# A change to a kernel

A Trainium2 kernel in raw Bass. Each change is traced through the code before it is run; then its result is given, and at the end why.

## The inputs

From the reference program:

~~~python
kernel_name = 'mk_seq_preln_d1_jaxref_r8_11ae5f'
~~~

The reference program's inputs, by name, type and shape:

~~~text
L0_attn_summaries: float32 [2, 1024, 128]
L0_attn_Wq: float32 [128, 128]
L0_attn_bq: float32 [128]
L0_attn_Wk: float32 [128, 128]
L0_attn_bk: float32 [128]
L0_attn_Wv: float32 [128, 128]
L0_attn_bv: float32 [128]
L0_attn_Wo: float32 [128, 128]
L0_attn_bo: float32 [128]
L0_ffn_n1_w: float32 [128]
L0_ffn_n2_w: float32 [128]
L0_ffn_wq: float32 [128, 128]
L0_ffn_wk: float32 [128, 128]
L0_ffn_wv: float32 [128, 128]
L0_ffn_wo: float32 [128, 128]
L0_ffn_qn_w: float32 [8]
L0_ffn_kn_w: float32 [8]
L0_ffn_gate_w: float32 [4, 128]
L0_ffn_e0_up: float32 [256, 128]
L0_ffn_e0_down: float32 [128, 256]
L0_ffn_e1_w1: float32 [256, 128]
L0_ffn_e1_w2: float32 [256, 128]
L0_ffn_e1_down: float32 [128, 256]
L0_ffn_e2_l1: float32 [256, 128]
L0_ffn_e2_l2: float32 [256, 256]
L0_ffn_e2_l3: float32 [256, 256]
L0_ffn_e2_l4: float32 [128, 256]
L0_ffn_e3_down: float32 [128, 128]
L0_ffn_e3_up: float32 [256, 128]
L0_ffn_e3_out: float32 [128, 256]
~~~

## The kernel

This version passes the check below. Parts that the changes do not touch are left out, as marked.

~~~python
from contextlib import ExitStack
import concourse.bass as bass
from concourse import mybir
F32 = mybir.dt.float32
BF16 = mybir.dt.bfloat16
U32 = mybir.dt.uint32
I32 = mybir.dt.int32
ALU = mybir.AluOpType
ACT = mybir.ActivationFunctionType
AX_X = mybir.AxisListType.X
P = 128
B, T, D = 2, 1024, 128
NT = B * T // P
TB = T // P
TOPK = 8
H, HD = 16, 8
HG = 4
NG = B * H // HG
CH = 512
HID = 256
E = 4
ZM = 32
ZW = D - ZM
NEG = -1.0e30
MARK = -3.0e38
FMAX = 3.4028234663852886e38
LN_EPS = 1e-5
RMS_EPS = 1.1920929e-07
ROWS = 48
PADR = 96
MROW = 96
EROWS = MROW + 3
Q_PARTS = (0, 0, 0, 1, 1, 2)
K_PARTS = (0, 1, 2, 0, 1, 0)
NBUF = 3
STACK_DMAS = 16 * 12
LAG = 2
STEPS = 12
EUNITS = 2 * STEPS
DIAGS = 16
W_COLS = {}
_at = 0
for _name, _n in (("Wq", D), ("Wk", D), ("Wv", D), ("Wo", D), ("qkv", 3 * D), ("wo", D), ("gate", E),
                  ("e0_up", HID), ("e1_w1", HID), ("e1_w2", HID), ("e2_l1", HID), ("e3_down", D), ("e3_up", HID)):
    W_COLS[_name] = (_at, _n)
    _at += _n
W_ALL = _at
W_ATT = 4 * D
V_COLS = {}
_at = 0
for _name, _n in (("e0_down", D), ("e1_down", D), ("e2_l2", HID), ("e2_l3", HID), ("e2_l4", D), ("e3_out", D)):
    V_COLS[_name] = (_at, _n)
    _at += _n
V_ALL = _at
def key_block_steps():
    out = []
    for c in range(2):
        for kb in range(4 * c + 4):
            diag = kb >= 4 * c
            out.append((c, kb, (kb - 4 * c) * P if diag else 0, diag))
    return out
def max_units():
    out = []
    for qi in range(TB):
        if qi >= 4:
            out += [(qi, j, 1, 0, CH, False) for j in range(HG)]
        w = P * (qi % 4 + 1)
        n = max(1, min(HG, CH // w)) if w != 3 * P else 1
        out += [(qi, j, n, CH * (qi // 4), w, True) for j in range(0, HG, n)]
    return out
KSTEPS = key_block_steps()
MUNITS = max_units()
MUN = len(MUNITS)
MUN_A = sum(u[0] < 4 for u in MUNITS)
def units_of_step(s):
    cols = [CH - k[2] for k in KSTEPS]
    return range(MUN * sum(cols[:s]) // sum(cols), MUN * sum(cols[:s + 1]) // sum(cols))
def order_of_step(s, more):
    out = [("e", 0), ("e", 1), ("v", None)]
    units = [("m", n) for n in units_of_step(s)] if more else []
    at = [0, 1, 2, 3]
    for i, m in reversed(list(enumerate(units))):
        out.insert(at[i * 4 // len(units)], m)
    return out
STEP_A = next(s for s in range(STEPS) if units_of_step(s).stop >= MUN_A)
MROWS_STEP = STEP_A + 2
BACK0_STEP = 8
BACK1_STEP = 3
LAST_A = NT + 4
LANE = {w: [] for w in range(40)}
for _w, _items in {
    0: [("xT", 2), ("q", 2)], 1: [("k", 2), ("v", 2)], 2: [("xT", 3), ("q", 3)], 3: [("k", 3), ("v", 3)],
    12: [("hT", 0), ("hT", 1), ("qkv", 0), ("qkv", 1)], 13: [("qkv", 2), ("qkv", 3), ("qkv", 4), ("qkv", 5)],
    14: [("qkv", 6), ("qkv", 7)],
    16: [("sp", 0)], 17: [("sp", 1), None, ("sp", 2)], 18: [("sp", 3), ("sp", 4), ("sp", 5)],
    20: [("hT", 2), ("hT", 3), ("qkv", 8), ("qkv", 9), ("qkv", 10), ("qkv", 11)],
    21: [("qkv", 12), ("qkv", 13), ("qkv", 14), ("qkv", 15)],
    24: [("sp", 6)], 25: [("sp", 7), ("sp", 8), ("sp", 9)], 26: [("sp", 10), ("sp", 11)],
}.items():
    LANE[_w] = _items
NORM_SLOT = (11, 19)
SCALE_SLOT = (12, 20)
P2_SLOT = ((14, 21), (14, 21), (15, 23))
HI_SLOT = (15, 15, 23, 23)
Y_SLOT = (19, 26)
FRONT = 27
M0_SLOTS = range(20, 27)
def lane_bank(item):
    kind, n = item
    if kind in ("hT", "qkv", "sp") and n >= {"hT": 2, "qkv": 8, "sp": 3}[kind]:
        return {"hT": n % 2, "qkv": 2 + n % 2, "sp": n % 2}[kind]
    return 7
def lane_before():
    last, out = {7: ("v", 1)}, {}
    for w in sorted(LANE):
        for item in filter(None, LANE[w]):
            b = lane_bank(item)
            out[item] = last.get(b)
            last[b] = item
    return out
LANE_BEFORE = lane_before()
TAIL = ({0: [("aoT", 0)], 1: [("aoT", 1)], 2: [("proj", 0), ("proj", 1)], 3: [("proj", 2), ("proj", 3)],
# ... lines 123 to 128 left out
EB = 5
def tail_bank(item):
    kind, n = item
    first = n < {"aoT": 2, "proj": TB, "xfT": 2, "gate": 1}[kind]
    return 4 + n % 2 if first and kind != "gate" else 5
def tail_before():
    last, out = {}, {}
    for part in TAIL:
        for k in sorted(part):
            for item in part[k]:
                out[item] = last.get(tail_bank(item))
                last[tail_bank(item)] = item
    return out
TAIL_BEFORE = tail_before()
def m0_units(w):
    k, n = w - M0_SLOTS.start, len(M0_SLOTS)
    return range(MUN * k // n, MUN * (k + 1) // n)
def build(nc, x, wts, wts2, cols, rows, out):
    ctx = ExitStack()
    with ctx:
        def sb(name, shape, dt=F32):
            return ctx.enter_context(nc.sbuf_tensor(name, shape, dt))
        def sem(name):
            return ctx.enter_context(nc.semaphore(name))
        ps = ctx.enter_context(nc.psum_tensor("ps", [P, 8, CH], F32))
# ... lines 154 to 167 left out
        STK = 4096
        AR = STK * NBUF + 6144
# ... lines 170 to 176 left out
        pt = ar[:, STK * NBUF:AR].rearrange("p (n j t) -> p n j t", n=3, j=HG)
        hid = ar[:, 0:15 * CH].rearrange("p (n t) -> p n t", n=15)
        qk = sb("qk", [P, 2, 4, 2 * D])
        sq = tmp[:].rearrange("p (n two) d -> p n (two d)", two=2)
        hs = sb("hs", [P, 3, TB * 2 * H])
        nqk = sb("nqk", [P, HD])
        parts = sb("parts", [P, 2, 3, 4, 2 * D], BF16)
        partT = sb("partT", [P, 3, 2, CH], BF16)
        va = sb("va", [P, NG, TB, HG * HD])
        vg = [sb(f"vg{u}", [P, TB, HG, 32]) for u in range(NBUF)]
        ao = sb("ao", [P, TB, B * D])
        avs = sb("avs", [P, 2, CH])
        rec = sb("rec", [P, 2, 4, HG])
        mxa = sb("mxa", [P, 3, HG, 4])
# ... lines 191 to 200 left out
        split = nc.dram_tensor("split", [6, B * D, T], BF16, kind="Internal").ap()
        def W(name, a=0, b=None):
            o, n = W_COLS[name]
            return w[:, o + a:o + (n if b is None else b)]
        def V(name, r, a=0, b=None):
            o, n = V_COLS[name]
            return w2[:, r, o + a:o + (n if b is None else b)]
        x_in = [sem(f"x_in{b}") for b in range(B)]
        wa_in = sem("wa_in")
# ... lines 210 to 268 left out
        vg_ready = sem("vg_ready")
        av_done = sem("av_done")
        avs_ready = sem("avs_ready")
        back_done = sem("back_done")
        norm_step = sem("norm_step")
        aoT_done = sem("aoT_done")
# ... lines 275 to 290 left out
        MOE = []
# ... lines 292 to 306 left out
        NB = len(MOE)
        SLOT = {}
        for name, _, _, hb, _ in MOE:
            SLOT[(name, hb)] = len(SLOT)
        ORDER = {(m[0], m[3]): i for i, m in enumerate(MOE)}
        def norm_x1_rsqrt(b):
            bt = slice(b * TB, (b + 1) * TB)
            return sm[:, 4:6, bt], sm[:, 0:2, bt], sm[:, 6:8, bt]
        def heads_rsqrt():
            return hs[:, 1, :], hs[:, 0, :], hs[:, 2, :]
        @block.sync
        def _(sp):
# ... lines 319 to 321 left out
            def load_stacks(g, u):
                src = split[:, bass.ds(g * 32, 32), :]
                for p in range(6):
                    one = src[Q_PARTS[p]].rearrange("(j d) (c t) -> d c j t", d=HD, c=2)
                    sp.dma_start(qst[u][8 * p:8 * p + 8], one).then_inc(stack_in[u], 16)
                    one = src[3 + K_PARTS[p]].rearrange("(j d) t -> d j t", d=HD)
                    sp.dma_start(kst[u][8 * p:8 * p + 8], one).then_inc(stack_in[u], 16)
            def load_rows(g, u, h):
                sp.wait_ge(m_rows_ready, 2 * g + h + 1)
                sp.dma_start(qst[u][MROW:MROW + 3, h].rearrange("p j (i t) -> p (j i) t", i=4),
                             mxT[0:48, h, :]).then_inc(rows_in[h], 16)
            def run(g, u, more, first=False, last=False):
                if more:
                    if not first:
                        sp.wait_ge(e_scored, g * EUNITS)
                    load_stacks(g + 2, (u + 2) % NBUF)
                load_rows(g, u, 1)
                if not last:
                    load_rows(g + 1, (u + 1) % NBUF, 0)
            for p in range(3):
# ... lines 342 to 358 left out
        def _(pool):
# ... lines 360 to 374 left out
            def zero_pads(u):
                if u == 1:
                    pool.wait_ge(x1_ready, NT)
                pool.memset(ar[:, STK * u:STK * (u + 1)], 0.0).then_inc(pad_zero, 1)
                pool.wait_ge(pad_zero, u + 1)
                pool.memset(kst[u][MROW:MROW + 3], 1.0).then_inc(pads_ready, 1)
                pool.wait_ge(pads_ready, u + 1)
            newton = [0]
            def step(ins):
                newton[0] += 1
                ins.then_inc(newton_step, 1)
                pool.wait_ge(newton_step, newton[0])
            def rsqrt_steps(n, y, val, scratch):
                pool.wait_ge(start_ready, n)
                for i in range(3):
                    step(pool.tensor_tensor(scratch, y, y, ALU.mult))
                    step(pool.tensor_tensor(scratch, scratch, val, ALU.mult))
                    step(pool.tensor_scalar(scratch, scratch, -0.5, 1.5, ALU.mult, ALU.add))
                    last = pool.tensor_tensor(y, y, scratch, ALU.mult)
                    if i < 2:
                        step(last)
                last.then_inc(rsqrt_ready, 1)
# ... lines 397 to 409 left out
            def copy_v(g, u):
                pool.tensor_copy(vg[u][:, :, :, 0:HD],
                                 va[:, bass.ds(g, 1)].rearrange("p o k (j d) -> p (o k) j d", j=HG)).then_inc(vg_ready, 1)
            pool.wait_ge(qkv_read, NT)
            copy_v(0, 0)
            zero_pads(2)
            def run(g, u, first=False, last=False):
                for s, (c, kb, off, diag) in enumerate(KSTEPS):
                    if diag:
                        for jj in range(2):
                            pool.wait_ge(e_exped, g * EUNITS + 2 * s + jj + 1)
                            pool.sem_inc(unit_taken, 1)
                            v = pt[:, s % 3, 2 * jj:2 * jj + 2, off:off + P]
                            pool.affine_select(out=v, in_=v, compare_op=ALU.is_ge, fill=0.0, base=0,
                                               pattern=[[0, 2], [1, P]], channel_multiplier=-1).then_inc(diag_done, 1)
                    if s == 4 and not last:
                        if not first:
                            pool.wait_ge(av_done, (g - 1) * STEPS + 1)
                        copy_v(g + 1, (u + 1) % NBUF)
            run(0, 0, first=True)
# ... lines 430 to 435 left out
        def _(act):
            act.dma_start(w[:, 0:W_ATT], wts[:, 0:W_ATT]).then_inc(wa_in, 16)
            act.dma_start(col[:], cols).then_inc(vec_in, 16)
            act.dma_start(row[:], rows.to_broadcast([P, 2 * D + 2 * HD])).then_inc(vec_in, 16)
            act.dma_start(w[:, W_ATT:W_ALL], wts[:, W_ATT:W_ALL]).then_inc(wf_in, 16)
            act.dma_start(w2[:], wts2.rearrange("(r p) n -> p r n", p=P)).then_inc(wf_in, 16)
            act.wait_ge(vec_in, 32)
            def lane(item):
                kind, n = item
                bank = ps[:, lane_bank(item), :]
                cols_ = slice(n * CH, (n + 1) * CH)
                if kind == "xT":
                    act.wait_ge(tr_done, n + 1)
                    nc.scalar.copy(tT[:, cols_], bank).then_inc(tT_ready, 1)
                elif kind == "q":
                    act.wait_ge(q_done, n + 1)
# ... lines 452 to 455 left out
                elif kind == "qkv":
                    z = n // 4
                    act.wait_ge(qkv_done, n + 1)
                    if n % 4 == 0 and z >= 2:
                        act.wait_ge(lo_ready, z - 1)
                    if n % TB == 0:
                        act.wait_ge(hT_done, 2 * (n // TB) + 2)
                    nc.scalar.copy(qk[:, z % 2, n % 4, :], bank[:, 0:2 * D])
                    nc.scalar.activation(sq[:, n % TB, :], bank[:, 0:2 * D], ACT.Square)
                    nc.scalar.copy(va[:, 4 * (n // TB):4 * (n // TB) + 4, n % TB, :],
                                   bank[:, 2 * D:3 * D].rearrange("p (g d) -> p g d", g=4)).then_inc(qkv_read, 1)
                elif kind == "sp":
                    z, p = n // 3, n % 3
                    act.wait_ge(spT_done, n + 1)
                    if z:
                        act.wait_ge(spT_stored[p], 16 * z)
                    nc.scalar.copy(partT[:, p].rearrange("p s t -> p (s t)"), bank.bitcast(BF16)).then_inc(spT_ready, 1)
                    act.wait_ge(spT_ready, n + 1)
                    b, q = z // 2, z % 2
                    act.dma_start(split.rearrange("(s q) f t -> q f s t", s=2)[p][b * D:(b + 1) * D, :, q * CH:(q + 1) * CH],
                                  partT[:, p]).then_inc(spT_stored[p], 16)
            def row_copy(g, h, first=False):
                act.wait_ge(m_rows_done, 2 * g + h + 1)
                if not first:
                    act.wait_ge(rows_in[h], 16 * g)
                nc.scalar.copy(mxT[0:48, h, :], ps[0:48, 7, 0:64].bitcast(BF16)).then_inc(m_rows_ready, 1)
            for c in range(2):
                act.wait_ge(tr_done, c + 1)
                nc.scalar.copy(tT[:, c * CH:(c + 1) * CH], ps[:, c, :]).then_inc(tT_ready, 1)
            for c in range(2):
                act.wait_ge(q_done, c + 1)
                nc.scalar.activation(qT[:, c * CH:(c + 1) * CH], ps[:, 2 + c, :], ACT.Identity,
                                     bias=col[:, 0:1]).then_inc(q_ready, 1)
            for t in range(FRONT):
# ... lines 490 to 492 left out
                if 3 <= t < NT + 3:
                    n = t - 3
                    act.wait_ge(av_a, n + 1)
                    if n >= 2:
                        act.wait_ge(wo_done, n - 1)
                    nc.scalar.copy(aT[:, n % 2, :], ps[:, 6, 0:P]).then_inc(aT_ready, 1)
                if lanes[1]:
                    lane(lanes[1])
                if t < NT:
                    wdt = P * (t % TB + 1)
                    act.wait_ge(chosen, t + 1)
                    if t >= 2:
                        act.wait_ge(psel_ready, t - 1)
                    nc.scalar.activation(prob[:, t % 2, 0:wdt], ps[:, 2 * (t % 2):2 * (t % 2) + 2, :].rearrange("p a b -> p (a b)")[:, 0:wdt],
                                         ACT.Exp, bias=negm[:, t:t + 1], scale=float(D) ** -0.5).then_inc(exped, 1)
                if 2 <= t < NT + 2:
                    n = t - 2
                    wdt = P * (n % TB + 1)
                    act.wait_ge(pT_done, n + 1)
                    if n >= 2:
                        act.wait_ge(av_a, n - 1)
                    nc.scalar.copy(pselT[:, n % 2, 0:wdt], ps[:, 4:6, :].rearrange("p a b -> p (a b)")[:, 0:wdt]).then_inc(pT_ready, 1)
                for item in lanes[2:]:
                    if item:
                        lane(item)
                if t in M0_SLOTS and MUN_A + 4 in m0_units(t):
                    row_copy(0, 0, first=True)
                if t in Y_SLOT:
                    b = Y_SLOT.index(t)
                    act.wait_ge(y_scale_ready, b + 1)
                    for n in range(b * TB, (b + 1) * TB):
                        nc.scalar.activation(ys[:, n, :], xs[:, n, :], ACT.Identity, bias=sm[:, 3, n:n + 1],
                                             scale=sm[:, 4, n:n + 1]).then_inc(y_ready, 1)
                for z in range(4):
                    if t == HI_SLOT[z]:
                        act.wait_ge(qk_normed, z + 1)
                        if z >= 2:
                            act.wait_ge(spT_done, 3 * (z - 1))
                        nc.scalar.copy(parts[:, z % 2, 0], qk[:, z % 2]).then_inc(hi_ready, 1)
                    if t == HI_SLOT[z] + 1:
                        act.wait_ge(r1_ready, z + 1)
                        nc.scalar.copy(parts[:, z % 2, 1], qk[:, z % 2]).then_inc(mid_ready, 1)
            def run(g, first=False, last=False):
                for s, (c, kb, off, diag) in enumerate(KSTEPS):
                    for jj in range(2):
                        act.wait_ge(e_scored, g * EUNITS + 2 * s + jj + 1)
                        if jj == 0 and not (first and s < 3):
                            act.wait_ge(av_done, g * STEPS + s - 2)
                        nc.scalar.activation(pt[:, s % 3, 2 * jj:2 * jj + 2, off:CH], ps[:, 2 * jj:2 * jj + 2, off:CH],
                                             ACT.Exp, scale=float(HD) ** -0.5).then_inc(e_exped, 1)
                    if s == 1:
                        row_copy(g, 1, first)
                    if s == MROWS_STEP and not last:
                        row_copy(g + 1, 0)
                    if last:
                        for item in TAIL[0].get(s, ()):
                            tail(item)
            def tail(item):
                kind, n = item
                bank = ps[:, tail_bank(item), :]
                if kind == "aoT":
                    act.wait_ge(aoT_done, n + 1)
                    nc.scalar.copy(tT[:, n * CH:(n + 1) * CH], bank).then_inc(aoT_ready, 1)
                elif kind == "xfT":
                    act.wait_ge(xfT_done, n + 1)
                    nc.scalar.activation(tT[:, n * CH:(n + 1) * CH], bank, ACT.Copy, scale=col[:, 3:4]).then_inc(xfT_ready, 1)
                elif kind == "gate":
                    act.wait_ge(gmax_ready, n + 1)
                    bt = slice(n * TB, (n + 1) * TB)
                    nc.scalar.activation(gl[:, 2, bt], gl[:, 1, bt], ACT.Exp).then_inc(gate_exp, 1)
            run(0, first=True)
            with act.Fori(0, 2) as i:
                for k in (1, 2, 3):
                    run(3 * i + k)
            run(7, last=True)
            for c in range(4):
                for i, (name, wn, nr, hb, src) in enumerate(MOE):
                    n = c * NB + i
                    for item in TAIL[1].get(n, ()):
                        tail(item)
                    act.wait_ge(hb_done, n + 1)
                    if c and i == 0:
                        act.wait_ge(down_done, 4 * c)
                    o = hid[:, SLOT[(name, hb)], :]
                    bank = ps[:, n % EB, :]
                    if name == "z1":
                        nc.scalar.activation(o, bank, ACT.Tanh, scale=0.5).then_inc(hb_read, 1)
                    elif name == "z2":
                        nc.scalar.copy(o, bank).then_inc(hb_read, 1)
                    else:
                        nc.scalar.activation(o, bank, ACT.Gelu).then_inc(hb_read, 1)
        @block.vector
        def _(dve):
            v = nc.vector
            count = [0]
            def link(ins):
                count[0] += 1
                ins.then_inc(vstep, 1)
                dve.wait_ge(vstep, count[0])
            def rsqrt(y, val, scratch):
                link(v.tensor_scalar(y.bitcast(U32), val.bitcast(U32), 1, None, ALU.logical_shift_right))
                link(v.tensor_scalar(y.bitcast(I32), y.bitcast(I32), -1.0, float(0x5f3759df), ALU.mult, ALU.add))
                for _ in range(3):
                    link(v.tensor_tensor(scratch, y, y, ALU.mult))
                    link(v.scalar_tensor_tensor(out=scratch, in0=scratch, scalar=-0.5, in1=val, op0=ALU.mult, op1=ALU.mult))
                    link(v.scalar_tensor_tensor(out=y, in0=scratch, scalar=1.5, in1=y, op0=ALU.add, op1=ALU.mult))
            def rsqrt_start(y, val, scratch):
                link(v.tensor_scalar(y.bitcast(U32), val.bitcast(U32), 1, None, ALU.logical_shift_right))
                v.tensor_scalar(y.bitcast(I32), y.bitcast(I32), -1.0, float(0x5f3759df), ALU.mult, ALU.add).then_inc(start_ready, 1)
            def stats(src, tiles):
                for t in tiles:
                    last = v.bn_stats(st[:, t, :], src[:, t, :])
                link(last)
                for t in tiles:
                    last = v.bn_aggr(mv[:, t, :], st[:, t, :])
                link(last)
# ... lines 609 to 618 left out
            def take_k(c, bank):
                dve.wait_ge(k_done, c + 1)
                v.tensor_scalar(kT[:, c * CH:(c + 1) * CH], ps[:, bank, :], col[:, 1:2], None, ALU.add).then_inc(k_ready, 1)
            def take_v(c, bank):
                dve.wait_ge(v_done, c + 1)
                v.tensor_tensor(vv[:, 4 * c:4 * c + 4, :], ps[:, bank, :].rearrange("p (t d) -> p t d", t=4),
                                row[:, 0:D].unsqueeze(1).to_broadcast([P, 4, D]), ALU.add).then_inc(v_ready, 1)
            for c in range(2):
                take_k(c, 4 + c)
                take_v(c, 6 + c)
            dve.wait_ge(xn_ready, NT)
            link(v.tensor_tensor(xs[:], xs[:], row[:, D:2 * D].unsqueeze(1).to_broadcast([P, NT, D]), ALU.add))
            def reduce_unit(g, n, first=False):
                qi, j, nh, k0, wdt, diag = MUNITS[n]
                if n == 0 and not first:
                    dve.wait_ge(max_step, 8 * g - 3)
                dve.wait_ge(m_scored, g * MUN + n + 1)
                which = 0 if qi < 4 else (2 if diag else 1)
                v.tensor_reduce(mxa[:, which, j:j + nh, qi % 4], ps[:, 4 + n % 2, 0:nh * wdt].rearrange("p (j k) -> p j k", j=nh),
                                AX_X, ALU.max).then_inc(m_reduced, 1)
            def split_maxima(g, h, first=False):
                a = mxa[:, 0 if h == 0 else 1].rearrange("p j i -> p (j i)")
                b = mxa[:, 0 if h == 0 else 2].rearrange("p j i -> p (j i)")
                base = (2 * g + h) * 4
                dve.wait_ge(m_reduced, g * MUN + (MUN_A if h == 0 else MUN))
                if not (first and h == 0):
                    dve.wait_ge(m_parts, 2 * g + h)
                v.tensor_tensor(mxm[:, 0], a, b, ALU.max).then_inc(max_step, 1)
                dve.wait_ge(max_step, base + 1)
                if not first:
                    dve.wait_ge(m_rows_done, 2 * g + h - 1)
                v.tensor_scalar(mxp[:, h, 0], mxm[:, 0], -1.0, None, ALU.mult).then_inc(max_step, 1)
                dve.wait_ge(max_step, base + 2)
                v.scalar_tensor_tensor(out=mxm[:, 1], in0=mxm[:, 0], scalar=-1.0, in1=mxp[:, h, 0],
                                       op0=ALU.mult, op1=ALU.subtract).then_inc(max_step, 1)
                dve.wait_ge(max_step, base + 3)
                v.tensor_copy(mxp[:, h, 1], mxm[:, 1]).then_inc(max_step, 1)
                dve.wait_ge(max_step, base + 4)
                v.tensor_tensor(mxp[:, h, 2], mxm[:, 1], mxp[:, h, 1], ALU.subtract).then_inc(m_parts, 1)
            def take_sums(g, c, first=False):
                dve.wait_ge(av_done, g * STEPS + (4 if c == 0 else STEPS))
                if not first:
                    dve.wait_ge(back_done, 2 * g + c)
                v.tensor_copy(avs[:, c, :], ps[:, 6, :]).then_inc(avs_ready, 1)
            def normalise(g, c, first=False):
                dve.wait_ge(back_done, 2 * g + c + 1)
                t4 = ps[:, 7, :].rearrange("p (i j d) -> p i j d", i=4, j=HG)
                if not first:
                    dve.wait_ge(turned, 2 * g + c)
                v.reciprocal(rec[:, c], t4[:, :, :, HD]).then_inc(norm_step, 1)
                dve.wait_ge(norm_step, 2 * g + c + 1)
                o = ao[:, 4 * c:4 * c + 4, bass.ds(g * HG * HD, HG * HD)].rearrange("p i (j d) -> p i j d", j=HG)
                v.tensor_tensor(o, t4[:, :, :, 0:HD], rec[:, c].unsqueeze(3).to_broadcast([P, 4, HG, HD]), ALU.mult).then_inc(turned, 1)
            def add_projection(t):
                if t == 0:
                    dve.wait_ge(y_ready, NT)
                dve.wait_ge(proj_done, t + 1)
                v.tensor_tensor(ys[:, t, ZM:D], ys[:, t, ZM:D], ps[:, tail_bank(("proj", t)), 0:ZW], ALU.add).then_inc(x2_ready, 1)
            def norm_x2(b):
                tiles = range(b * TB, (b + 1) * TB)
                bt = slice(b * TB, (b + 1) * TB)
                dve.wait_ge(x2_ready, (b + 1) * TB)
                stats(ys, tiles)
                link(v.tensor_tensor(sm[:, 2, bt], mv[:, bt, 0], mv[:, bt, 0], ALU.mult))
                link(v.tensor_tensor(sm[:, 2, bt], sm[:, 2, bt], mv[:, bt, 1], ALU.add))
                link(v.tensor_scalar(sm[:, 0, bt], sm[:, 2, bt], RMS_EPS, None, ALU.add))
                rsqrt(sm[:, 4, bt], sm[:, 0, bt], sm[:, 7, bt])
                for t in tiles:
                    v.tensor_scalar(tmp[:, t, :], ys[:, t, :], sm[:, 4, t:t + 1], None, ALU.mult).then_inc(xf_ready, 1)
                link(v.tensor_tensor(xs[:, bt], xs[:, bt], ys[:, bt], ALU.add))
            def gate(b):
                bt = slice(b * TB, (b + 1) * TB)
                raw, logit, num, prb, win, cmp_ = (gl[:, i, bt] for i in range(6))
                top, total, inv = (ga[:, i, bt] for i in range(3))
                dve.wait_ge(gate_done, b + 1)
                link(v.tensor_copy(raw, ps[:, tail_bank(("gate", b)), 0:TB * E].rearrange("p (t e) -> p t e", t=TB)))
                link(v.tensor_tensor(cmp_, raw, raw, ALU.is_equal))
                link(v.memset(logit, 0.0))
                link(v.copy_predicated(logit, cmp_.bitcast(U32), raw))
                link(v.tensor_scalar(logit, logit, FMAX, -FMAX, ALU.min, ALU.max))
                link(v.tensor_reduce(top, logit, AX_X, ALU.max))
                v.tensor_tensor(logit, logit, top.unsqueeze(2).to_broadcast([P, TB, E]), ALU.subtract).then_inc(gmax_ready, 1)
                dve.wait_ge(gate_exp, b + 1)
                link(v.tensor_reduce(total, num, AX_X, ALU.add))
                link(v.reciprocal(inv, total))
                link(v.tensor_tensor(prb, num, inv.unsqueeze(2).to_broadcast([P, TB, E]), ALU.mult))
                link(v.memset(win, 0.0))
                for a in range(E):
                    for o in range(a + 1, E):
                        link(v.tensor_tensor(cmp_[:, :, 0], prb[:, :, a], prb[:, :, o], ALU.is_ge))
                        v.tensor_tensor(win[:, :, a], win[:, :, a], cmp_[:, :, 0], ALU.add)
                        link(v.scalar_tensor_tensor(out=win[:, :, o], in0=win[:, :, o], scalar=1.0, in1=cmp_[:, :, 0],
                                                    op0=ALU.add, op1=ALU.subtract))
                link(v.scalar_tensor_tensor(out=prb, in0=win, scalar=2.0, in1=prb, op0=ALU.is_ge, op1=ALU.mult))
                link(v.tensor_reduce(total, prb, AX_X, ALU.add))
                link(v.tensor_scalar(total, total, 1e-8, None, ALU.add))
                link(v.reciprocal(inv, total))
                link(v.tensor_tensor(prb, prb, inv.unsqueeze(2).to_broadcast([P, TB, E]), ALU.mult))
            def run(g, first=False, last=False):
                for s in range(STEPS):
                    if s == 2 and not first:
                        take_sums(g - 1, 1)
                    if s == BACK1_STEP + 1 and not first:
                        normalise(g - 1, 1)
                    if s == 4 + LAG:
                        take_sums(g, 0, first)
                    if s == BACK0_STEP + 1:
                        normalise(g, 0, first)
                    if not last:
                        for n in units_of_step(s):
                            reduce_unit(g + 1, n)
                        if s == STEP_A:
                            split_maxima(g + 1, 0)
                    else:
                        for kind, t in TAIL[0].get(s, ()):
                            if kind == "proj":
                                add_projection(t)
                        if s == X2_STEP:
                            norm_x2(0)
                if not last:
                    split_maxima(g + 1, 1)
            def norm_x1(b):
                tiles = range(b * TB, (b + 1) * TB)
                bt = slice(b * TB, (b + 1) * TB)
                dve.wait_ge(x1_stats, (b + 1) * TB)
                for t in tiles:
                    last = v.bn_aggr(mv[:, t, :], st[:, t, :])
                link(last)
                link(v.tensor_scalar(sm[:, 0, bt], mv[:, bt, 1], LN_EPS, None, ALU.add))
                link(v.scalar_tensor_tensor(out=sm[:, 1, bt], in0=sm[:, 0, bt], scalar=RMS_EPS, in1=mv[:, bt, 1],
                                            op0=ALU.mult, op1=ALU.add))
                rsqrt_start(*norm_x1_rsqrt(b))
            def scale_x1(b):
                tiles = range(b * TB, (b + 1) * TB)
                bt = slice(b * TB, (b + 1) * TB)
                dve.wait_ge(rsqrt_ready, 2 * b + 1)
                v.scalar_tensor_tensor(out=sm[:, 3, bt], in0=mv[:, bt, 0], scalar=-1.0, in1=sm[:, 4, bt],
                                       op0=ALU.mult, op1=ALU.mult).then_inc(y_scale_ready, 1)
                for t in tiles:
                    v.tensor_scalar(tmp[:, t, :], xs[:, t, :], mv[:, t, 0:1], sm[:, 5, t:t + 1], ALU.subtract, ALU.mult).then_inc(xn_ready, 1)
            for t in range(FRONT):
# ... lines 760 to 795 left out
                for z in range(4):
                    one = qk[:, z % 2]
                    if t == HI_SLOT[z] + 2:
                        dve.wait_ge(mid_ready, z + 1)
                        v.tensor_tensor(parts[:, z % 2, 2], one, parts[:, z % 2, 1], ALU.subtract).then_inc(lo_ready, 1)
                    if t == HI_SLOT[z] + 1:
                        dve.wait_ge(hi_ready, z + 1)
                        v.tensor_tensor(one, one, parts[:, z % 2, 0], ALU.subtract).then_inc(r1_ready, 1)
                if t in P2_SLOT[0]:
                    b = P2_SLOT[0].index(t)
                    dve.wait_ge(qkv_read, TB * (b + 1))
                    if b:
                        dve.wait_ge(qk_scaled, 2)
                    v.tensor_reduce(hs[:, 1, :], sq.rearrange("p t (h d) -> p (t h) d", d=HD), AX_X, ALU.add).then_inc(ms_ready, 1)
                if t in P2_SLOT[1]:
                    dve.wait_ge(ms_ready, P2_SLOT[1].index(t) + 1)
                    link(v.tensor_scalar(hs[:, 0, :], hs[:, 1, :], 1.0 / HD, RMS_EPS, ALU.mult, ALU.add))
                    rsqrt_start(*heads_rsqrt())
                if t in P2_SLOT[2]:
                    dve.wait_ge(rsqrt_ready, 2 * P2_SLOT[2].index(t) + 2)
                    for z in range(2):
                        q4 = qk[:, z].rearrange("p t (h d) -> p (t h) d", d=HD)
                        half = hs[:, 1, z * 8 * H:(z + 1) * 8 * H].unsqueeze(2).to_broadcast([P, 8 * H, HD])
                        v.tensor_tensor(q4, q4, half, ALU.mult).then_inc(qk_scaled, 1)
                if t in M0_SLOTS:
                    for n in m0_units(t):
                        reduce_unit(0, n, first=True)
                        if n == MUN_A - 1:
                            split_maxima(0, 0, first=True)
            split_maxima(0, 1, first=True)
            run(0, first=True)
            with dve.Fori(0, 2) as i:
                for k in (1, 2, 3):
                    run(3 * i + k)
            run(7, last=True)
            take_sums(7, 1)
            normalise(7, 1)
            gate(0)
            dve.wait_ge(turned, 2 * NG)
            for c in range(4):
                for i, (name, wn, nr, hb, src) in enumerate(MOE):
                    n = c * NB + i
                    for kind, t in TAIL[1].get(n, ()):
                        if kind == "proj":
                            add_projection(t)
                        if kind == "gate":
                            gate(1)
                    if n == X2_BLOCK:
                        norm_x2(1)
                    if name == "z1":
                        t1 = hid[:, SLOT[("z1", hb)], :]
                        dve.wait_ge(hb_read, n + 1)
                        v.scalar_tensor_tensor(out=t1, in0=t1, scalar=1.0, in1=ps[:, n % EB, :],
                                               op0=ALU.add, op1=ALU.mult).then_inc(glu_ready, 1)
                    if name == "z2":
                        t1 = hid[:, SLOT[("z1", hb)], :]
                        dve.wait_ge(hb_read, n + 1)
                        dve.wait_ge(glu_ready, 4 * c + hb + 1)
                        v.scalar_tensor_tensor(out=t1, in0=hid[:, SLOT[("z2", hb)], :], scalar=0.5, in1=t1,
                                               op0=ALU.mult, op1=ALU.mult).then_inc(glu_ready, 1)
                for t in range(4 * c, 4 * c + 4):
                    dve.wait_ge(down_done, t + 1)
                    for e in range(E):
                        ins = v.scalar_tensor_tensor(out=xs[:, t, ZM:D], in0=ps[:, 6 + t % 2, e * ZW:(e + 1) * ZW], scalar=gl[:, 3, t, e:e + 1],
                                                     in1=xs[:, t, ZM:D], op0=ALU.mult, op1=ALU.add)
                        if e < E - 1:
                            link(ins)
                        else:
                            ins.then_inc(out_ready, 1)
        @block.tensor
        def _(pe):
            mm = nc.tensor.matmul
            def turn(dst, src):
                return nc.tensor.transpose(dst, src, ident[:])
            pe.wait_ge(const_ready, 12)
            def turn_tiles(bank, c, first):
                for i in range(4):
                    pe.wait_ge(xn_ready, first + 4 * c + i + 1)
                    last = turn(ps[:, bank, i * P:(i + 1) * P], tmp[:, 4 * c + i, :])
                return last
            def values_of(bank, c):
                for i in range(4):
                    t = 4 * c + i
                    last = mm(ps[:, bank, i * P:(i + 1) * P], tT[:, t * P:(t + 1) * P], W("Wv"), start=True, stop=True)
                return last
# ... lines 881 to 883 left out
            for c in range(2):
                pe.wait_ge(tT_ready, c + 1)
                r = tT[:, c * CH:(c + 1) * CH]
                mm(ps[:, 2 + c, :], W("Wq"), r, start=True, stop=True).then_inc(q_done, 1)
                mm(ps[:, 4 + c, :], W("Wk"), r, start=True, stop=True).then_inc(k_done, 1)
                values_of(6 + c, c).then_inc(v_done, 1)
            def lane(item):
# ... lines 891 to 899 left out
                elif kind == "q":
                    pe.wait_ge(tT_ready, n + 1)
                    mm(bank, W("Wq"), tT[:, n * CH:(n + 1) * CH], start=True, stop=True).then_inc(q_done, 1)
                elif kind == "k":
                    mm(bank, W("Wk"), tT[:, n * CH:(n + 1) * CH], start=True, stop=True).then_inc(k_done, 1)
                elif kind == "v":
                    values_of(b, n).then_inc(v_done, 1)
# ... lines 907 to 913 left out
                elif kind == "sp":
# ... lines 915 to 917 left out
                    for s in range(2):
                        for i in range(4):
                            last = nc.tensor.transpose(bb[:, s * CH + i * P:s * CH + (i + 1) * P],
                                                       parts[:, z % 2, p, i, s * D:(s + 1) * D], identb[:])
                    last.then_inc(spT_done, 1)
            def max_unit(g, u, n, first=False):
                qi, j, nh, k0, wdt, diag = MUNITS[n]
                if not (first and n < 2):
                    pe.wait_ge(m_reduced, g * MUN + n - 1)
                bank = ps[:, 4 + n % 2, :]
                for a in range(nh):
                    last = mm(bank[:, a * wdt:(a + 1) * wdt], qst[u][0:PADR, qi // 4, j + a, (qi % 4) * P:(qi % 4 + 1) * P],
                              kst[u][0:PADR, j + a, k0:k0 + wdt], start=True, stop=not diag)
                    if diag:
                        last = mm(bank[:, (a + 1) * wdt - P:(a + 1) * wdt], identb[:], maskb[:], start=False, stop=True)
                last.then_inc(m_scored, 1)
            def row_copy(g, h):
                pe.wait_ge(m_parts, 2 * g + h + 1)
                bank = ps[:, 7, 0:64].bitcast(BF16)
                nc.tensor.transpose(bank, mxp[:, h].rearrange("p a b -> p (a b)"), identb[:]).then_inc(m_rows_done, 1)
            def back(g, c):
                pe.wait_ge(avs_ready, 2 * g + c + 1)
                for i in range(4):
                    last = turn(ps[:, 7, i * P:(i + 1) * P], avs[:, c, i * P:(i + 1) * P])
                last.then_inc(back_done, 1)
            def values(g, u, s, first=False):
                c, kb, off, diag = KSTEPS[s]
                if kb == 0:
                    if not (first and c == 0):
                        pe.wait_ge(avs_ready, 2 * g + c)
                    if c == 0:
                        pe.wait_ge(vg_ready, g + 1)
                if diag:
                    nd = sum(KSTEPS[i][3] for i in range(s + 1))
                    pe.wait_ge(diag_done, g * DIAGS + 2 * nd)
                else:
                    pe.wait_ge(e_exped, g * EUNITS + 2 * s + 2)
                for j in range(HG):
                    last = mm(ps[32 * j:32 * j + 32, 6, off:CH], vg[u][:, kb, j, :], pt[:, s % 3, j, off:CH],
                              start=(kb == 0), stop=(kb == 4 * c + 3))
                last.then_inc(av_done, 1)
            def tail(item):
                kind, n = item
                bank = ps[:, tail_bank(item), :]
                before = TAIL_BEFORE[item]
                if before:
                    read = {"aoT": aoT_ready, "proj": x2_ready, "xfT": xfT_ready, "gate": gmax_ready}
                    pe.wait_ge(read[before[0]], before[1] + 1)
                elif kind == "aoT":
                    pe.wait_ge(m_reduced, NG * MUN)
                if kind == "aoT":
                    if n % 2 == 0:
                        pe.wait_ge(turned, NG * (n // 2 + 1))
                    for i in range(4):
                        b, qi = n // 2, (4 * n + i) % TB
                        last = turn(bank[:, i * P:(i + 1) * P], ao[:, qi, b * D:(b + 1) * D])
                    last.then_inc(aoT_done, 1)
                elif kind == "proj":
                    pe.wait_ge(aoT_ready, n // 4 + 1)
                    mm(bank[:, 0:ZW], tT[:, n * P:(n + 1) * P], W("wo", ZM, D), start=True, stop=True).then_inc(proj_done, 1)
                elif kind == "xfT":
                    for i in range(4):
                        pe.wait_ge(xf_ready, 4 * n + i + 1)
                        last = turn(bank[:, i * P:(i + 1) * P], tmp[:, 4 * n + i, :])
                    last.then_inc(xfT_done, 1)
                elif kind == "gate":
                    pe.wait_ge(xfT_ready, 2 * n + 2)
                    for i in range(TB):
                        t = n * TB + i
                        last = mm(bank[:, i * E:(i + 1) * E], tT[:, t * P:(t + 1) * P], W("gate"), start=True, stop=True)
                    last.then_inc(gate_done, 1)
            def run(g, stacks_of_next, u, first=False, last=False):
                for s, (c, kb, off, diag) in enumerate(KSTEPS):
                    if s == 0:
                        pe.wait_ge(rows_in[0], 16 * (g + 1))
                    if s == 4:
                        pe.wait_ge(rows_in[1], 16 * (g + 1))
                    if s == 0 and not last:
                        pe.wait_ge(stack_in[(u + 1) % NBUF], stacks_of_next)
                    for what, n in order_of_step(s, not last):
                        if what == "m":
                            max_unit(g + 1, (u + 1) % NBUF, n)
                        elif what == "e":
                            if not (first and s == 0):
                                pe.wait_ge(e_exped, g * EUNITS + 2 * s + n - 1)
                            for j in (2 * n, 2 * n + 1):
                                ins = mm(ps[:, j, off:CH], kst[u][0:EROWS, j, kb * P:(kb + 1) * P], qst[u][0:EROWS, c, j, off:CH],
                                         start=True, stop=True)
                            ins.then_inc(e_scored, 1)
                        elif s >= LAG:
                            values(g, u, s - LAG, first)
                        elif not first:
                            values(g - 1, (u - 1) % NBUF, STEPS + s - LAG)
                    if s == 1:
                        if first:
                            pe.wait_ge(m_rows_ready, 1)
                        else:
                            pe.wait_ge(turned, 2 * g - 1)
                        row_copy(g, 1)
                    if s == BACK1_STEP and not first:
                        pe.wait_ge(m_rows_ready, 2 * g + 2)
                        back(g - 1, 1)
                    if s == MROWS_STEP and not last:
                        if first:
                            pe.wait_ge(m_rows_ready, 2)
                        else:
                            pe.wait_ge(turned, 2 * g)
                        row_copy(g + 1, 0)
                    if s == BACK0_STEP:
                        if last:
                            pe.wait_ge(turned, 2 * g)
                        else:
                            pe.wait_ge(m_rows_ready, 2 * g + 3)
                        back(g, 0)
                    if last:
                        for item in TAIL[0].get(s, ()):
                            tail(item)
            for t in range(FRONT):
# ... lines 1036 to 1040 left out
                if t < NT:
# ... lines 1042 to 1045 left out
                    if t >= 2:
                        pe.wait_ge(exped, t - 1)
                    for k0 in range(0, P * (qi + 1), CH):
                        n = min(CH, P * (qi + 1) - k0)
                        bank = ps[:, 2 * (t % 2) + k0 // CH, :]
                        diag = k0 + n == P * (qi + 1)
                        last = mm(bank[:, 0:n], qT[:, t * P:(t + 1) * P], kT[:, b * T + k0:b * T + k0 + n], start=True, stop=not diag)
                        if diag:
                            last = mm(bank[:, n - P:n], identb[:], maskb[:], start=False, stop=True)
                    last.then_inc(scored, 1)
                if lanes[0]:
# ... lines 1057 to 1093 left out
            run(7, None, 1, last=True)
            for s in range(STEPS - LAG, STEPS):
                values(7, 1, s)
            pe.wait_ge(turned, 2 * NG - 1)
            back(7, 1)
            for c in range(4):
                r = tT[:, c * CH:(c + 1) * CH]
                for i, (name, wn, nr, hb, src) in enumerate(MOE):
                    n = c * NB + i
                    for item in TAIL[1].get(n, ()):
                        tail(item)
                    if n == 0:
# ... lines 1106 to 1116 left out
                    for q in range(nr):
                        if nr == 1:
                            wt, rr = W(wn, hb * P, (hb + 1) * P), (hid[:, SLOT[(src, 0)], :] if src else r)
                        else:
                            wt, rr = V(wn, q, hb * P, (hb + 1) * P), hid[:, SLOT[(src, q)], :]
                        ins = mm(ps[:, n % EB, :], wt, rr, start=(q == 0), stop=(q == nr - 1))
# ... lines 1123 to 1125 left out
                for t in range(4 * c, 4 * c + 4):
                    if t < 2:
                        pe.wait_ge(turned, 2 * NG)
                    else:
                        pe.wait_ge(out_ready, t - 1)
                    cc = (t % 4) * P
                    for e, (hn, wn) in enumerate((("h0", "e0_down"), ("z1", "e1_down"), ("a3", "e2_l4"), ("u3", "e3_out"))):
                        for q in range(2):
                            ins = mm(ps[:, 6 + t % 2, e * ZW:(e + 1) * ZW], hid[:, SLOT[(hn, q)], cc:cc + P], V(wn, q, ZM, D),
                                     start=(q == 0), stop=(q == 1))
                    ins.then_inc(down_done, 1)
_A = ("Wq", "Wk", "Wv", "Wo")
def kernel(**inputs):
# ... lines 1139 to 1141 left out
    def a(n):
        return np.asarray(inputs["L0_attn_" + n])
    def f(n):
        return np.asarray(inputs["L0_ffn_" + n])
    arrays = {
# ... lines 1147 to 1149 left out
        "wts2": np.ascontiguousarray(np.concatenate(
            [f(n).T for n in ("e0_down", "e1_down", "e2_l2", "e2_l3", "e2_l4", "e3_out")], axis=1)),
        "cols": np.ascontiguousarray(np.stack([a("bq"), a("bk"), f("n1_w"), f("n2_w")], axis=1)),
        "rows": np.ascontiguousarray(np.concatenate([a("bv"), a("bo"), f("qn_w"), f("kn_w")])[None]),
    }
    nc = bacc.Bacc("TRN2", target_bir_lowering=False, num_devices=1)
    args = [nc.dram_tensor("in_" + n, v.shape, mybir.dt.from_np(v.dtype), kind="ExternalInput").ap() for n, v in arrays.items()]
    args.append(nc.dram_tensor("out", (B, T, D), F32, kind="ExternalOutput").ap())
# ... lines 1158 to 1161 left out
~~~

## The check

Each version is built for the chip and then run in the instruction-level simulator with its race detector on. The run must end, and the outputs must be finite and agree with the reference within bounds. A version can fail by a data race, a semaphore race, a deadlock, NaN or inf, wrong values, a read of memory that it has not written, or a refusal by the build. The simulator fills memory that was never written with NaN and refuses most reads of bytes that still belong to an earlier tile.

## Change 1, to the kernel above

~~~diff
--- before.py
+++ after.py
@@ -84,6 +84,8 @@
     return out
 STEP_A = next(s for s in range(STEPS) if units_of_step(s).stop >= MUN_A)
 MROWS_STEP = STEP_A + 2
+TAKE1_STEP = 3
+TAKE0_STEP = 7
 BACK0_STEP = 8
 BACK1_STEP = 3
 LAST_A = NT + 4
@@ -532,8 +534,17 @@
                     if t == HI_SLOT[z] + 1:
                         act.wait_ge(r1_ready, z + 1)
                         nc.scalar.copy(parts[:, z % 2, 1], qk[:, z % 2]).then_inc(mid_ready, 1)
+            def take_sums(g, c, first=False):
+                act.wait_ge(av_done, g * STEPS + (4 if c == 0 else STEPS))
+                if not first:
+                    act.wait_ge(back_done, 2 * g + c)
+                nc.scalar.copy(avs[:, c, :], ps[:, 6, :]).then_inc(avs_ready, 1)
             def run(g, first=False, last=False):
                 for s, (c, kb, off, diag) in enumerate(KSTEPS):
+                    if s == TAKE1_STEP and not first:
+                        take_sums(g - 1, 1)
+                    if s == TAKE0_STEP:
+                        take_sums(g, 0, first)
                     for jj in range(2):
                         act.wait_ge(e_scored, g * EUNITS + 2 * s + jj + 1)
                         if jj == 0 and not (first and s < 3):
@@ -544,6 +555,8 @@
                         row_copy(g, 1, first)
                     if s == MROWS_STEP and not last:
                         row_copy(g + 1, 0)
+                    if last and s == STEPS - 1:
+                        take_sums(g, 1)
                     if last:
                         for item in TAIL[0].get(s, ()):
                             tail(item)
@@ -655,11 +668,6 @@
                 v.tensor_copy(mxp[:, h, 1], mxm[:, 1]).then_inc(max_step, 1)
                 dve.wait_ge(max_step, base + 4)
                 v.tensor_tensor(mxp[:, h, 2], mxm[:, 1], mxp[:, h, 1], ALU.subtract).then_inc(m_parts, 1)
-            def take_sums(g, c, first=False):
-                dve.wait_ge(av_done, g * STEPS + (4 if c == 0 else STEPS))
-                if not first:
-                    dve.wait_ge(back_done, 2 * g + c)
-                v.tensor_copy(avs[:, c, :], ps[:, 6, :]).then_inc(avs_ready, 1)
             def normalise(g, c, first=False):
                 dve.wait_ge(back_done, 2 * g + c + 1)
                 t4 = ps[:, 7, :].rearrange("p (i j d) -> p i j d", i=4, j=HG)
@@ -716,12 +724,8 @@
                 link(v.tensor_tensor(prb, prb, inv.unsqueeze(2).to_broadcast([P, TB, E]), ALU.mult))
             def run(g, first=False, last=False):
                 for s in range(STEPS):
-                    if s == 2 and not first:
-                        take_sums(g - 1, 1)
                     if s == BACK1_STEP + 1 and not first:
                         normalise(g - 1, 1)
-                    if s == 4 + LAG:
-                        take_sums(g, 0, first)
                     if s == BACK0_STEP + 1:
                         normalise(g, 0, first)
                     if not last:
@@ -828,7 +832,6 @@
                 for k in (1, 2, 3):
                     run(3 * i + k)
             run(7, last=True)
-            take_sums(7, 1)
             normalise(7, 1)
             gate(0)
             dve.wait_ge(turned, 2 * NG)
~~~

### Trace

1. The diff, hunk by hunk.
 - New constants `TAKE1_STEP = 3` and `TAKE0_STEP = 7`.
 - The scalar engine gains `take_sums(g, c)`. It waits on `av_done` and `back_done`, reads PSUM bank 6, writes `avs[:, c, :]` and increments `avs_ready`.
 - The scalar `run` calls `take_sums(g - 1, 1)` before the exps of step 3, and `take_sums(g, 0)` before the exps of step 7.
 - The last scalar run calls `take_sums(g, 1)` after the exps of step 11.
 - The vector engine loses its `take_sums` definition, its calls at s == 2 and s == 4 + LAG == 6, and `take_sums(7, 1)` after the last run.

2. Operands. `nc.scalar.copy(avs[:, c, :], ps[:, 6, :])` reads 512 fp32 in one bank and writes SBUF fp32. The Trainium skill's PSUM page allows ScalarE to read PSUM. `avs` is `[P, 2, CH]`, so c = 0 and 1 are in bounds. The builder has no evident reason to refuse it.

3. Waits removed from the vector queue: `av_done` at g*12+4 and g*12+12, and `back_done` at 2g+c. Does `normalise` need them? It waits `back_done` at 2g+c+1 itself. `back` waits `avs_ready` at 2g+c+1, which follows the moved copy. The chain to `normalise` stays whole.

4. Step numbers. `KSTEPS` has c=0 with kb 0..3 at indices 0..3, and c=1 with kb 0..7 at indices 4..11. Column counts are 512, 384, 256, 128, then 512 five times, then 384, 256, 128, for a sum of 4608. `MUNITS` for qi 0..3 has 1+2+4+4 = 11 units, so `MUN_A` = 11. For qi 4..7 there are 16 full units plus 11 more, so `MUN` = 38. The stop of step 3 is 38*1280//4608 = 10. The stop of step 4 is 38*1792//4608 = 14. So `STEP_A` = 4 and `MROWS_STEP` = 6.

5. The c = 1 take in run g, not first. Does the tensor queue wait for it before giving the scalar queue what it needs? At tensor step 2, the two "e" items come before "v". The item `values(g, u, 0)` waits `avs_ready` >= 2g. The scalar engine finishes the step 2 exps from those "e" items, with `av_done` >= 12g supplied by `values(g-1, ..., 11)` at tensor step 1. It then reaches step 3. There `take_sums(g-1, 1)` waits `av_done` >= 12g and `back_done` >= 2g-1, the latter from `back(g-1, 0)` at step 8 of the previous run. Both are met. No row copy sits between scalar step 2 and that take, because row copies come at s == 1 and s == 6. This take closes.

6. The c = 0 take in run 0. Tensor steps 0 to 5 first. Step 1 issues `row_copy(0, 1)` after waiting `m_rows_ready` >= 1 from the front. The scalar engine at s == 1 waits `m_rows_done` >= 2, which that transpose gives. `values(0, u, 0)` at step 2 has first and c == 0, so it skips the `avs_ready` wait. `values(0, u, 3)` at step 5 brings `av_done` to 4. Nothing stalls so far.

7. Tensor step 6 in run 0. `order_of_step` keeps e, e, v, with "m" items inserted among them. The "e" items wait `e_exped` >= 11 and 12, from the step 5 exps, and bring `e_scored` to 14. Then "v" is `values(0, u, 6 - LAG = 4)`, with `KSTEPS[4]` = (1, 0, 0, False). kb == 0 and c == 1, so `if not (first and c == 0): pe.wait_ge(avs_ready, 2 * g + c)` demands `avs_ready` >= 1. Only after the whole order loop does the tensor queue reach `if s == MROWS_STEP and not last:` and `row_copy(g + 1, 0)`.

8. Scalar step 6 in run 0. The exps wait `e_scored` >= 13 and 14, and `av_done` >= 4. All are met. Then `if s == MROWS_STEP and not last: row_copy(g + 1, 0)` runs with g+1 = 1, h = 0, so `act.wait_ge(m_rows_done, 3)`. Increments so far are `row_copy(0, 0)` in the front and `row_copy(0, 1)`, so the value is 2. The third comes from the tensor engine's `row_copy(1, 0)`, which lies behind the "v" of step 7 above.

9. Who can give `avs_ready` >= 1? The only increments left are in the scalar `take_sums`. The first call is `take_sums(0, 0, True)` at `s == TAKE0_STEP` = 7. In program order it comes after the scalar `row_copy(1, 0)` of s == 6. The cycle is as follows:
 - The tensor queue, at `values(0, u, 4)`, waits for `avs_ready` 1.
 - That increment is behind the scalar queue's wait for `m_rows_done` 3.
 - That increment is behind the tensor queue's `values(0, u, 4)`.

10. Can queue reordering break it? The Trainium skill's TensorE page lets only LDWEIGHTS be pulled ahead, while matmuls stay in program order, and ScalarE is strict FIFO. The waits are explicit instructions on each sequencer. Before the change the take sat on the vector queue at s == 6, ahead of nothing that needs `m_rows_done` 3, so the cycle did not exist.

11. Could the vector engine stop earlier? In step 4 of run 0 `split_maxima(1, 0)` waits `m_reduced` and `m_parts` >= 2, the latter from the front's two calls. Its `m_rows_done` >= 1 is met. It does not depend on `avs`, and stalls only later, for instance at `normalise(0, 0)` on `back_done`.

12. The tail take. `take_sums(7, 1)` comes after the step 11 exps and waits `av_done` >= 96. The tensor engine reaches that in the post-run `values(7, 1, s)`. Tensor TAIL[0] items at step 11, if any, are partly left out. The run never gets there.

13. Is a race met first? Before the stall no take has been issued, so bank 6 and `avs` have no new access in run 0. The removed vector copies do not run either. The omitted lines (partly left out: kernel, lane) do not alter the printed run code or the only `avs_ready` increments shown.

14. Weighing. The cycle of step 9 is certain on every schedule and occurs in the first attention group at step 6. No other fault precedes it. The forecast is that the tensor and scalar engines wait on each other for ever.

Verdict before the run: it deadlocks (chance of passing: 2 in 100).

### Result

The version deadlocked.

~~~text
DeadlockException: Deadlock detected!
simulate(): machine quiescent with 17 timeline(s) still parked — deadlock:
  core 0 I-101: parked on SemWait { wait: SyncWait { sync_type: semaphore, id: 159, ant_name: Some("m_rows_ready"), wait_mode: sem_ge_imm, wait_value: Some(3), wait_reg: None }, receive_overhead_ns: 0 }
  core 0 I-1114: parked on SemWait { wait: SyncWait { sync_type: semaphore, id: 158, ant_name: Some("m_rows_done"), wait_mode: sem_ge_imm, wait_value: Some(3), wait_reg: None }, receive_overhead_ns: 4 }
  core 0 I-2479: parked on SemWait { wait: SyncWait { sync_type: semaphore, id: 154, ant_name: Some("m_scored"), wait_mode: sem_ge_imm, wait_value: Some(61), wait_reg: None }, receive_overhead_ns: 7 }
[cut]
~~~

## Trying a fix

Steps 7 to 9 found it: I-1114 waits for `m_rows_done` 3, the scalar `row_copy(1, 0)`; I-101 waits for `m_rows_ready` 3; I-2479 waits for `m_scored` 61, unit 22 of g = 1, issued after the blocked "v". The take must precede that row copy.

~~~diff
--- before.py
+++ after.py
@@ -86,5 +86,5 @@
 MROWS_STEP = STEP_A + 2
 TAKE1_STEP = 3
-TAKE0_STEP = 7
+TAKE0_STEP = 6
 BACK0_STEP = 8
 BACK1_STEP = 3
~~~

At scalar step 6 the take needs `av_done` 12g+4 from tensor step 5 and `back_done` 2g from tensor step 3, both free of step 6. It then frees `values(g, u, 4)` and the row transpose. The remaining risk is the last take: it precedes the step 11 tail items, and their table is partly left out. An `xfT` and a dependent `gate` both at step 11 would close a second cycle; separate steps are likelier. Chance of passing: 85 in 100.

The patched version passed the check.

The run confirms that the cycle is gone and that the last take closes, a risk the forecast weighed by a guess at the left-out tail table. The patched version was not run on a chip. It cures the fault and keeps the move, giving up only the later slot. "The take must precede that row copy" is too strong: by the printed lines `MROWS_STEP` = 5 would also clear tensor step 6 (not run).

## Why change 1 failed

The rule comes from the code: each queue meets its waits in program order, so no wait before a signalling copy may depend on what follows its consumer's wait. Before the change the vector queue took the sums at s == 4 + LAG, and no wait ahead of that take needed the third row transpose. A chip would hang too (not run); the Trainium skill's hang page names unsatisfiable waits as a cause.

The trace in hindsight. The forecast was right; steps 7 to 9 decided it.

Step 10 is false: "ahead of nothing that needs `m_rows_done` 3". `split_maxima(2, 0)` in run 1 lies behind the vector take and waits 2*2 + 0 - 1 = 3.

Step 11 is false: "stalls only later, for instance at `normalise(0, 0)`". The vector queue stops at its own step 6, in `reduce_unit(1, 22)`, before that `normalise` at s == 9.

The count of 2 for `m_rows_done` in step 8 includes the tensor queue's `row_copy(0, 0)` in the front, whose call is not among the printed lines. The count holds all the same: the scalar queue passed its wait for 2 at s == 1 of run 0 before it parked on 3. The tail take that step 12 left open closes: the patched version keeps it and passed.

To carry over. When a copy that signals another engine moves to a different queue, list the waits standing before its new place and check whether any is supplied only after the consumer's wait for that copy. Compute the derived step constants, since one step can decide it.
